# A change to a kernel

A Trainium2 kernel in raw Bass. Each change is traced through the code before it is run; then its result is given, and at the end why.

## The inputs

The reference program's inputs, by name, type and shape:

~~~text
L0_attn_x: float32 [2, 2048, 256]
L0_attn_W_attn: float32 [256, 768]
L0_attn_b_attn: float32 [768]
L0_attn_W_proj: float32 [256, 256]
L0_attn_b_proj: float32 [256]
L0_attn_omega: float32 [16, 128]
L0_ffn_Wg: float32 [4, 256]
L0_ffn_bg: float32 [4]
L0_ffn_Wi: float32 [1024, 256]
L0_ffn_Wo: float32 [256, 1024]
L0_ffn_A: float32 [4, 4, 256]
L0_ffn_B: float32 [4, 1024, 4]
L0_c: float32 [2, 256]
L0_wmod: float32 [256, 1536]
~~~

## The kernel

This version passes the check below. Parts that the changes do not touch are left out, as marked.

~~~python
from contextlib import ExitStack
import concourse.bass as bass
from concourse import mybir
P = 128
B, SEQ, C = 2, 2048, 256
H, DH, M = 16, 16, 128
F, E, R = 1024, 4, 4
T = 512
NT = T // P
KT = C // P
FT = F // P
NB = B * SEQ // T
BLOCKS_PER_ROW = SEQ // T
PAIRS = H // 2
# ... lines 15 to 22 stand in the diff
EPS_LN = 1e-5
EPS_DEN = 1e-6 * M
Q_SCALE = DH ** -0.5
TILES = 6
PAD = -3.0e38
ALU = mybir.AluOpType
ACT = mybir.ActivationFunctionType
AX = mybir.AxisListType
F32 = mybir.dt.float32
F32R = mybir.dt.float32r
BF16 = mybir.dt.bfloat16
CONSTS = {"ident": P, "causal": P, "headsum": VA, "prio": E}
class Signal:
    def __init__(self, sem, per):
        self.sem, self.per = sem, per
    def at(self, n, c):
        return n * self.per + c
# ... lines 40 to 46 stand in the diff
            return ctx.enter_context(nc.sbuf_tensor(name, shape, dt))
        def sig(name, per=0):
            return Signal(ctx.enter_context(nc.semaphore(name)), per)
        const = sb("const", [P, sum(CONSTS.values())])
        at, cols = 0, {}
        for name, width in CONSTS.items():
            cols[name] = const[:, at:at + width]
            at += width
        ident, causal, headsum, prio = (cols[name] for name in CONSTS)
        wa_r, wa_l = sb("wa_r", [P, KT, 3 * C], F32R), sb("wa_l", [P, KT, 3 * C], F32R)
        wi_r, wi_l = sb("wi_r", [P, KT, F], F32R), sb("wi_l", [P, KT, F], F32R)
        wo_t = sb("wo_t", [P, FT, C])
        wp = sb("wp", [P, KT, C])
# ... lines 60 to 70 stand in the diff
        mod2 = sb("mod2", [P, B, 3 * C + 2 * KT])
        mod1_now = sb("mod1_now", [P, 2 * KT])
        mod2_now = sb("mod2_now", [P, 3 * C])
# ... lines 74 to 86 stand in the diff
        phq = sb("phq", [P, 2, GROUP, T])
        phkT = sb("phkT", [P, 2, 2, T])
        am_phk = sb("am_phk", [P, 3, GROUP, T])
        am = am_phk[:, 0]
        prod_sb, oT_sb = sb("prod_sb", [P, NT, 2, P]), sb("oT_sb", [P, NT, P])
        s_sb = sb("s_sb", [P, NT, P])
        state = sb("state", [P, 2, GROUPS, P])
        den, rden = sb("den", [P, NT, GROUP]), sb("rden", [P, NT, GROUP])
# ... lines 95 to 101 stand in the diff
        ex, exo = sb("ex", [P, NT, E + 1]), sb("exo", [P, NT, E + 1])
        wsum, w1 = sb("wsum", [P, NT]), sb("w1", [P, NT])
        qk_sq = phq[:, 0]
        g, rho = phq[:, 1, 0:3], phq[:, 1, 3]
        yT = phkT[:, 0]
        r2, lg = am[:, 0:2], am[:, 2]
        h_f, qk_f = am_phk[:, 1, 0:2], am_phk[:, 1, 2:4]
        flat = lambda ap: ap.rearrange("p a t -> p (a t)")
        wmod_raw = [flat(phq[:, k])[:, 0:6 * C] for k in range(KT)]
        wa_raw = [flat(phkT[:, k])[:, 0:3 * C] for k in range(KT)]
# ... lines 112 to 117 stand in the diff
        ring = [bank(f"ring{i}") for i in range(4)]
        pa = [bank("pa0"), bank("pa1")]
        prod = ctx.enter_context(nc.psum_tensor("prod", [P, NT, 2, P], F32))
        pb = [prod[:, 2 * b:2 * b + 2].rearrange("p c k m -> p (c k m)") for b in range(2)]
        qk_bank = [pa[0], pa[1], ring[2], ring[3]]
        z_bank = [ring[2], ring[3], ring[0], ring[1]]
        ld_first, ld_late, ld_low = sig("ld_first"), sig("ld_late"), sig("ld_low")
        om_parts, om_moved = sig("om_parts"), sig("om_moved")
        set_vec, set_act, set_pe, set_pool = sig("set_vec"), sig("set_act"), sig("set_pe"), sig("set_pool")
        late_pe, late_vec, late_act = sig("late_pe"), sig("late_vec"), sig("late_act")
        x_loaded, tok_free = sig("x_loaded", 16), sig("tok_free", 1)
        ln1_vec, ln1_pool, hn_ready = sig("ln1_vec", 9), sig("ln1_pool", 2), sig("hn_ready", 4)
        hT_ps, hT_full, hT_parts = sig("hT_ps", 2), sig("hT_full", 2), sig("hT_parts", 4)
# ... lines 131 to 138 stand in the diff
        prod_ps, d_ps = sig("prod_ps", GROUPS), sig("d_ps", GROUPS)
        copied = [sig("copied0", GROUPS), sig("copied1", GROUPS)]
        s_step, read_ps = sig("s_step", (NT + 1) * GROUPS), sig("read_ps", GROUPS)
        oT_added, o_ps, y_step = sig("oT_added", GROUPS), sig("o_ps", GROUPS), sig("y_step", 3 * GROUPS)
        mod2_set = sig("mod2_set", 1)
        yT_ps, yT_done, prj_ps = sig("yT_ps", 2), sig("yT_done", 2), sig("prj_ps", 2)
        xr_loaded, xr_biased, x2_step = sig("xr_loaded", 16), sig("xr_biased", 1), sig("x2_step", 4)
        ln2_vec, ln2_pool, h2n_ready = sig("ln2_vec", 9), sig("ln2_pool", 2), sig("h2n_ready", 4)
        h2_ps, h2_full, h2_parts = sig("h2_ps", 2), sig("h2_full", 2), sig("h2_parts", 4)
        lg_ps, lg_done, lt_ps = sig("lg_ps", 1), sig("lg_done", 1), sig("lt_ps", 1)
        low_split, low_masked = sig("low_split", 2), sig("low_masked", 2)
        rt, rt_exp, mask_ps, rho_done = sig("rt", 24), sig("rt_exp", 1), sig("mask_ps", 3), sig("rho_done", 1)
        z1_ps, r1_done, z2_ps = sig("z1_ps", FT), sig("r1_done", FT), sig("z2_ps", FT)
        g_step, wo_mm, fin = sig("g_step", 2 * FT), sig("wo_mm", FT), sig("fin", 6)
        out_done = sig("out_done", 32)
# ... lines 154 to 156 left out
            return rows[n] if isinstance(n, int) else rows[bass.ds(n, 1)].rearrange("o p t c -> p (o t) c")
        def over_tiles(row, k):
            return row.rearrange("p (o w) -> p o w", o=1).broadcast_to([P, k, row.shape[1]])
        def last_bc(ap, k):
            return ap.broadcast_to([ap.shape[0], ap.shape[1], k])
        block = ctx.enter_context(nc.Block())
        @block.sync
        def _(sp):
            def move(dst, src):
                return sp.dma_start(dst.bitcast(F32), src.bitcast(F32))
            first = [
# ... lines 168 to 177 stand in the diff
            for dst, src in first:
                sp.dma_start(dst, src, allow_slow_non_contiguous=True).then_inc(ld_first.sem, 16)
            late = [(wi_raw[k].rearrange("p (t d) -> p t d", t=FT // 2),
                     wi.rearrange("(k t p) d -> k p t d", k=2, p=P)[k]) for k in range(2)]
            late += [(wo_raw[k], wo[k * P:(k + 1) * P, :]) for k in range(KT)]
            late += [(wp[:], w_proj.rearrange("(k p) n -> p k n", p=P))]
            late += [(lora_raw[:, :, e, :], lora_b[e].rearrange("(t p) r -> p t r", p=P)) for e in range(E)]
            assert len(late) == LATE_LOADS
            for dst, src in late:
                sp.dma_start(dst, src).then_inc(ld_late.sem, 16)
            sp.dma_start(xr[:], x_rows[0]).then_inc(xr_loaded.sem, 16)
            sp.wait_ge(set_pool.sem, 1)
            a_rows = lora_a.rearrange("e r d -> (e r) d")
            for q in range(3):
                sp.dma_start(low_raw[32 * q:32 * q + LORA, :], a_rows).then_inc(ld_low.sem, 16)
            sp.dma_start(low_raw[LOGIT_ROW:LOGIT_ROW + E, :], wg).then_inc(ld_low.sem, 16)
# ... lines 194 to 224 stand in the diff
                    wait(sp, fin, n, 3 * b + 3)
                    sp.dma_start(dst[:, 2 * b:2 * b + 2, :],
                                 tg[:, b, :].rearrange("p (t c) -> p t c", t=2)).then_inc(out_done.sem, 16)
            front_moves(0)
            with sp.Fori(0, NB - 1) as i:
                wait(sp, tok_free, i, 1)
                sp.dma_start(tok[:], block_rows(x_rows, i + 1)).then_inc(x_loaded.sem, 16)
                front_moves(i + 1)
                ffn_stores(i)
                sp.dma_start(xr[:], block_rows(x_rows, i + 1)).then_inc(xr_loaded.sem, 16)
            ffn_stores(NB - 1)
            wait(sp, out_done, NB, out_done.per)
        @block.tensor
        def _(pe):
            def split3(dst, w_r, w_l, v_r, v_l, first, last):
                pe.matmul(dst, w_r, v_r, start=first, stop=False)
                pe.matmul(dst, w_l, v_r, start=False, stop=False)
                return pe.matmul(dst, w_r, v_l, start=False, stop=last)
            def setup_mods():
                pe.wait_ge(ld_first.sem, 16 * FIRST_LOADS)
                pe.wait_ge(set_vec.sem, 4)
                for m, which in enumerate((1, 0, 4, 3)):
                    for half in range(KT):
                        col = (m * KT + half) * B
                        for k in range(KT):
                            pe.matmul(pa[0][:, col:col + B],
                                      wmod_raw[k][:, which * C + half * P:which * C + half * P + P],
                                      sT[:, k, :], start=k == 0, stop=k == KT - 1)
                for which, dst in ((2, pb[0]), (5, pb[1])):
                    for b in range(B):
                        for k in range(KT):
                            mm = pe.matmul(dst[:, b * C:(b + 1) * C], s_rep[:, k, b, :],
                                           wmod_raw[k][:, which * C:(which + 1) * C],
# ... lines 258 to 265 left out
            def qk(n, j):
                if j == 0:
                    wait(pe, hT_parts, n, 4)
                for k in range(KT):
                    w = slice(j * P, (j + 1) * P)
# ... lines 271 to 273 left out
            def norms(n):
                wait(pe, sq_ready, n, 4)
                for j in range(4):
                    mm = pe.matmul(pa[0][j * VA:(j + 1) * VA, :], headsum, qk_sq[:, j, :], start=True, stop=True)
                mm.then_inc(norm_mm.sem, 1)
            def values(n):
                for t in range(NT):
                    dst = pb[t // 2][:, t % 2 * C:(t % 2 + 1) * C]
                    tt = slice(t * P, (t + 1) * P)
                    for k in range(KT):
                        mm = split3(dst, h_r[:, k, tt], h_l[:, k, tt],
                                    wa_r[:, k, 2 * C:3 * C], wa_l[:, k, 2 * C:3 * C], k == 0, k == KT - 1)
                    if t % 2:
                        mm.then_inc(v_ps.sem, 1)
            def setup_late():
# ... lines 289 to 291 left out
                for k in range(KT):
                    for half in range(2):
                        for t in range(4):
                            mm = pe.transpose(ring[2 * k + half][:, t * P:(t + 1) * P],
                                              wi_raw[half][:, t * C + k * P:t * C + (k + 1) * P], ident)
# ... lines 297 to 305 left out
                pe.wait_ge(late_vec.sem, 2)
                for k in range(KT):
                    mm = pe.transpose(ring[0][:, k * P:(k + 1) * P], low_raw[:, k * P:(k + 1) * P], ident)
                mm.then_inc(late_pe.sem, 1)
                pe.wait_ge(set_pool.sem, 9)
                pe.wait_ge(late_vec.sem, 6)
                for half, src in enumerate((mk1, mk2)):
                    for t in range(4):
                        mm = pe.transpose(ring[1 + half][0:LROWS, t * P:(t + 1) * P], src[:, t, :], ident)
                    mm.then_inc(late_pe.sem, 1)
                pe.wait_ge(late_vec.sem, 12)
# ... lines 317 to 325 stand in the diff
                    if tile >= 4:
                        wait(pe, exp_done, n, tile - 3)
                    if k < 4:
                        mm = pe.matmul(dst[:], omega_x[:, k // 2 * M:(k // 2 + 1) * M], xq[:, k % 2, p, :],
                                       start=True, stop=True)
                    else:
                        for c in range(2):
                            t = (2 * (k - 4) + c) * P
                            mm = pe.matmul(dst[:, c * 2 * M:(c + 1) * 2 * M], xq[:, 1, p, t:t + P], omega_x[:],
                                           start=True, stop=True)
                    mm.then_inc(proj_ps.sem, 1)
            def scores(n, q, a):
# ... lines 338 to 340 left out
                for c in range(NT):
                    tt = slice(c * P, (c + 1) * P)
# ... lines 343 to 345 left out
            def products(n, gr):
# ... lines 347 to 350 left out
                wait(pe, am_done, n, GROUP * (gr + 1))
                wait(pe, exp_done, n, 2 * TILES * (gr + 1))
                for j in range(GROUP):
                    rows = slice(j * VA, (j + 1) * VA)
                    for c in range(NT):
                        both = am_phk[:, 0:2 + gr % 2:1 + gr % 2, j, c * P:(c + 1) * P]
                        mm = pe.matmul(prod[rows, c], v_ones[:, c, GROUP * gr + j, :], both, start=True, stop=True)
                mm.then_inc(prod_ps.sem, 1)
            def state_transpose(n, gr):
                for c in range(NT):
                    if c % 2 == 0:
                        wait(pe, copied[c // 2], n, gr + 1)
                    mm = pe.transpose(prod[:, c, 1, :], prod_sb[:, c, 1, :], ident)
                mm.then_inc(d_ps.sem, 1)
            def state_reads(n, gr):
                wait(pe, s_step, n, (NT + 1) * (gr + 1))
                for j in range(GROUP):
                    rows = slice(j * VA, (j + 1) * VA)
# ... lines 369 to 372 left out
            def out_transpose(n, gr):
                wait(pe, oT_added, n, gr + 1)
                for c in range(NT):
                    mm = pe.transpose(prod[:, c, 0, :], oT_sb[:, c, :], ident)
                mm.then_inc(o_ps.sem, 1)
            def attend(n, front_next):
# ... lines 379 to 387 left out
                for gr in range(GROUPS):
# ... lines 389 to 393 left out
                    elif front_next:
# ... lines 395 to 402 left out
                    if last and front_next:
# ... lines 404 to 416 left out
            def projection(n):
                wait(pe, yT_done, n, KT)
                for t in range(NT):
                    dst = (pa[1], ring[2])[t // 2][:, t % 2 * C:(t % 2 + 1) * C]
                    for k in range(KT):
                        mm = pe.matmul(dst, yT[:, k, t * P:(t + 1) * P], wp[:, k, :], start=k == 0, stop=k == KT - 1)
                    if t % 2:
                        mm.then_inc(prj_ps.sem, 1)
            def base(n, f):
# ... lines 426 to 429 left out
                w = slice(f * P, (f + 1) * P)
                for k in range(KT):
                    split3(z_bank[f % 4][:], wi_r[:, k, w], wi_l[:, k, w], h_r[:, k, :], h_l[:, k, :], k == 0, False)
            def ffn_head(n, front_next):
                wait(pe, h2n_ready, n, NT)
                for k, dst in enumerate((ring[3], ring[0])):
                    for t in range(NT):
                        mm = pe.transpose(dst[:, t * P:(t + 1) * P], tok[:, t, k * P:(k + 1) * P], ident)
# ... lines 438 to 446 left out
                if front_next:
                    wait(pe, norm_full, n + 1, 1)
                base(n, 1)
                rows = slice(LOGIT_ROW, LOGIT_ROW + E)
                for t in range(NT):
                    mm = pe.transpose(pa[0][:, t * E:(t + 1) * E], lg[rows, t * P:(t + 1) * P], ident[rows, rows])
                mm.then_inc(lt_ps.sem, 1)
                base(n, 2)
            def masks(n):
                for q, (src, w, need, dst) in enumerate(((mk1, LROWS, 18, pa[1]), (mk2, LROWS, 21, pb[0]),
                                                         (None, P, 22, pb[1]))):
                    wait(pe, rt, n, need)
                    for t in range(NT):
                        tile = src[:, t, :] if src is not None else r2[:, 0, t * P:(t + 1) * P]
                        mm = pe.transpose(dst[0:w, t * P:(t + 1) * P], tile, ident)
                    mm.then_inc(mask_ps.sem, 1)
            def experts(n):
                for f in range(FT + 3):
                    if f < FT:
# ... lines 466 to 479 stand in the diff
                        wait(pe, g_step, n, 2 * k + 2)
                        for t in range(NT):
                            mm = pe.matmul(pa[t // 2][:, t % 2 * C:(t % 2 + 1) * C], g[:, k % 3, t * P:(t + 1) * P],
                                           wo_t[:, k, :], start=k == 0 and t % 2 == 0, stop=k == FT - 1,
                                           skip_group_check=True)
                        mm.then_inc(wo_mm.sem, 1)
            setup_mods()
            transpose1(0)
            pe.wait_ge(set_vec.sem, SETUP_VEC)
            for j in range(4):
                qk(0, j)
# ... lines 491 to 493 left out
            pe.wait_ge(om_moved.sem, 16 * 7)
            pe.nop().then_inc(tok_free.sem, 1)
            def after_attend(n, front_next):
                if front_next:
# ... lines 498 to 500 left out
                if front_next:
                    norms(n + 1)
                projection(n)
                if front_next:
                    values(n + 1)
                ffn_head(n, front_next)
# ... lines 507 to 514 left out
        def _(act):
# ... lines 516 to 525 left out
            def front_qk(n, j):
                wait(act, qk_ps, n, j + 1)
                if j >= 2:
                    wait(act, qk_split, n, 2 * (j - 2) + 2)
                act.activation(qk_f[:, j % 2, :], qk_bank[j][:], ACT.Identity, bias=qk_bias[:, j:j + 1],
# ... lines 531 to 533 left out
            def front_norm(n):
                wait(act, norm_mm, n, 1)
                wait(act, qk_split, n, 6)
                act.activation(qk_f[:, 0, :], pa[0][:], ACT.Copy).then_inc(norm_full.sem, 1)
# ... lines 538 to 545 left out
            def features(n, q, tiles):
                for k in tiles:
# ... lines 548 to 550 left out
                    if k >= 4:
                        c = 2 * (k - 4) * P
                        dst = am_phk[:, 1 + slot, 2 * (q % 2):2 * (q % 2) + 2, c:c + 2 * P]\
                            .rearrange("p a (c m) -> p c a m", c=2)
                        src = ring[tile % 4][:].rearrange("p (c a m) -> p c a m", c=2, a=2)
                    else:
                        dst = (phq[:, slot, 2 * (q % 2) + k // 2, :], phkT[:, q % 2, k // 2, :])[k % 2]
                        src = ring[tile % 4][:]
                    act.activation(dst, src, ACT.Exp).then_inc(exp_done.sem, 1)
            def attend(n, front_next):
                for q in range(3):
                    features(n, q, range(TILES))
                for gr in range(GROUPS):
                    ahead = 2 * gr + 3
                    if ahead < PAIRS:
                        features(n, ahead, range(4))
                    wait(act, prod_ps, n, gr + 1)
                    act.activation(prod_sb[:, 0:2].rearrange("p c k m -> p (c k m)"), pb[0],
                                   ACT.Copy).then_inc(copied[0].sem, 1)
                    if ahead < PAIRS:
                        features(n, ahead, range(4, TILES))
                    if ahead + 1 < PAIRS:
                        features(n, ahead + 1, range(TILES))
                if front_next:
# ... lines 575 to 579 left out
            def ffn(n):
                for k, src in enumerate((ring[3], ring[0])):
                    wait(act, h2_ps, n, k + 1)
                    act.activation(h_f[:, k, :], src[:], ACT.Identity,
# ... lines 584 to 591 left out
                for f in range(FT):
# ... lines 593 to 595 left out
                    act.activation(g[:, f % 3, :], z_bank[f % 4][:], ACT.Relu).then_inc(r1_done.sem, 1)
# ... lines 597 to 603 left out
            def after_attend(n, front_next):
                if front_next:
# ... lines 606 to 608 left out
                if front_next:
# ... lines 610 to 617 left out
        def _(dve):
            setup_count = [0]
            def step(ins):
                setup_count[0] += 1
                ins.then_inc(set_vec.sem, 1)
                dve.wait_ge(set_vec.sem, setup_count[0])
            def setup():
                dve.wait_ge(set_act.sem, 1)
                step(dve.tensor_scalar(ex[:, 0, 0:KT * B], sT[:].rearrange("p k b -> p (k b)"), 1.0, None, ALU.add))
                step(dve.reciprocal(exo[:, 0, 0:KT * B], ex[:, 0, 0:KT * B]))
                step(dve.tensor_tensor(sT[:].rearrange("p k b -> p (k b)"), cT[:].rearrange("p k b -> p (k b)"),
# ... lines 629 to 639 stand in the diff
                dve.wait_ge(set_pe.sem, 1)
                cols_ps = pa[0][:, 0:8 * B].rearrange("p (m b) -> p b m", b=B)
                step(dve.tensor_scalar(mod1[:, :, 0:KT], cols_ps[:, :, 0:2], 1.0, None, ALU.add))
                step(dve.tensor_copy(mod1[:, :, KT:2 * KT], cols_ps[:, :, 2:4]))
                step(dve.tensor_scalar(mod2[:, :, 3 * C:3 * C + KT], cols_ps[:, :, 4:6], 1.0, None, ALU.add))
                step(dve.tensor_copy(mod2[:, :, 3 * C + KT:3 * C + 2 * KT], cols_ps[:, :, 6:8]))
                for q, src in enumerate(pb):
                    rows = src.rearrange("p (b c) -> p b c", b=B)
                    gate = mod2[:, :, q * C:(q + 1) * C]
                    tmp = y[:, 0:2, :]
                    step(dve.tensor_copy(tmp, rows))
                    step(dve.scalar_tensor_tensor(gate, tmp, -1.0, tmp, ALU.mult, ALU.max))
# ... lines 652 to 658 stand in the diff
                step(dve.memset(v_ones[:, :, :, DH:VA], 1.0))
                assert setup_count[0] == SETUP_VEC
            def statistics(n, src, vec):
                for t in range(NT):
                    dve.bn_stats(stats[:, t, :], src[:, t, :]).then_inc(vec.sem, 1)
                wait(dve, vec, n, NT)
                row = n // BLOCKS_PER_ROW
                row_mod1 = mod1[:, row, :] if isinstance(n, int) else \
                    mod1[:, bass.ds(row, 1), :].rearrange("p o c -> p (o c)")
                row_mod2 = mod2[:, row, 3 * C:] if isinstance(n, int) else \
                    mod2[:, bass.ds(row, 1), 3 * C:].rearrange("p o c -> p (o c)")
# ... lines 670 to 673 left out
            def normalize_apply(n, src, pool, ready):
                wait(dve, pool, n, 2)
                for t in range(NT):
                    dve.tensor_scalar(tok[:, t, :], src[:, t, :], mv[:, t, 0:1], rstd[:, t:t + 1],
                                      ALU.subtract, ALU.mult).then_inc(ready.sem, 1)
            def ln1_stats(n, first):
                if first:
                    dve.wait_ge(ld_first.sem, 16 * FIRST_LOADS)
                else:
                    wait(dve, x_loaded, n - 1, 16)
                statistics(n, tok, ln1_vec)
            def split_h(n, full, parts):
                for k in range(KT):
                    wait(dve, full, n, k + 1)
                    dve.tensor_copy(h_r[:, k, :], h_f[:, k, :]).then_inc(parts.sem, 1)
                    wait(dve, parts, n, 2 * k + 1)
                    dve.tensor_tensor(h_l[:, k, :], h_f[:, k, :], h_r[:, k, :].bitcast(F32),
# ... lines 691 to 701 stand in the diff
                dve.tensor_copy(norm_r[:], qk_f[:, 0, :]).then_inc(norm_split.sem, 1)
                wait(dve, norm_split, n, 1)
                dve.tensor_tensor(norm_l[:], qk_f[:, 0, :], norm_r[:].bitcast(F32),
                                  ALU.subtract).then_inc(norm_split.sem, 1)
            def values(n):
                for b in range(2):
                    wait(dve, v_ps, n, b + 1)
                    dve.tensor_tensor(v_ones[:, 2 * b:2 * b + 2, :, 0:DH],
                                      pb[b].rearrange("p (t h d) -> p t h d", t=2, d=DH),
                                      over_tiles(v_bias[:], 2).rearrange("p t (h d) -> p t h d", d=DH),
                                      ALU.add).then_inc(v_done.sem, 1)
            def setup_late():
                for k in range(KT):
                    for half in range(2):
                        q = 2 * k + half
                        dve.wait_ge(late_pe.sem, q + 1)
                        w = slice(half * T, (half + 1) * T)
                        dve.tensor_copy(wi_r[:, k, w], ring[q][:]).then_inc(late_vec.sem, 1)
                        dve.wait_ge(late_vec.sem, 2 * q + 1)
                        dve.tensor_tensor(wi_l[:, k, w], ring[q][:], wi_r[:, k, w].bitcast(F32),
                                          ALU.subtract).then_inc(late_vec.sem, 1)
                for half in range(2):
                    dve.wait_ge(late_pe.sem, 10 + half)
                    w = slice(half * T, (half + 1) * T)
                    dve.tensor_copy(lora_w[:, w], ring[1 + half][0:LROWS, :]).then_inc(late_vec.sem, 1)
                    dve.wait_ge(late_vec.sem, 9 + 2 * half)
                    dve.tensor_tensor(lora_w[32:64, w], ring[1 + half][32:64, :], lora_w[32:64, w].bitcast(F32),
                                      ALU.subtract).then_inc(late_vec.sem, 1)
            def causal_scores(n, q, a):
                wait(dve, a_ps, n, 2 * q + a + 1)
                dve.tensor_tensor(am[:, 2 * (q % 2) + a, :].rearrange("p (c t) -> p c t", c=NT),
                                  pa[a][:].rearrange("p (c t) -> p c t", c=NT),
                                  over_tiles(causal, NT), ALU.min).then_inc(am_done.sem, 1)
# ... lines 735 to 745 left out
            def add_reads(n, gr):
                wait(dve, read_ps, n, gr + 1)
                dve.tensor_tensor(oT_sb[:], prod_sb[:, :, 0, :], prod[:, :, 1, :], ALU.add).then_inc(oT_added.sem, 1)
            def divide(n, gr):
                wait(dve, o_ps, n, gr + 1)
                o = prod[:, :, 0, :].rearrange("p c (j d) -> p c j d", j=GROUP)
                dve.tensor_scalar(den[:], o[:, :, :, DH], EPS_DEN, None, ALU.add).then_inc(y_step.sem, 1)
# ... lines 753 to 755 left out
                dve.tensor_tensor(y[:, :, gr * GROUP * DH:(gr + 1) * GROUP * DH]
                                  .rearrange("p c (j d) -> p c j d", j=GROUP), o[:, :, :, 0:DH],
                                  rden[:].rearrange("p c (j o) -> p c j o", o=1).broadcast_to([P, NT, GROUP, DH]),
                                  ALU.mult).then_inc(y_step.sem, 1)
            def attend(n, front_next):
# ... lines 761 to 763 left out
                for gr in range(GROUPS):
# ... lines 765 to 767 left out
                    dve.tensor_copy(prod_sb[:, 2:4].rearrange("p c k m -> p (c k m)"), pb[1])\
# ... lines 769 to 775 left out
                    elif front_next:
# ... lines 777 to 781 left out
                    if front_next and gr == 0:
                        ln1_stats(n + 1, False)
                    if front_next and gr == 1:
                        normalize_apply(n + 1, tok, ln1_pool, hn_ready)
            def residual(n):
                wait(dve, out_done, n, out_done.per)
                wait(dve, mod2_set, n, 1)
                for b, src in enumerate((pa[1], ring[2])):
                    wait(dve, prj_ps, n, b + 1)
                    dve.tensor_tensor(tg[:, b, :].rearrange("p (t c) -> p t c", t=2),
                                      src[:].rearrange("p (t c) -> p t c", t=2),
                                      over_tiles(ga_now, 2), ALU.mult).then_inc(x2_step.sem, 1)
# ... lines 794 to 799 left out
            def router(n):
# ... lines 801 to 807 left out
                dve.tensor_copy(low[:], lg[0:LROWS]).then_inc(low_split.sem, 1)
                wait(dve, low_split, n, 1)
                dve.tensor_tensor(low[64:96, :], lg[64:96], low[64:96, :].bitcast(F32),
                                  ALU.subtract).then_inc(low_split.sem, 1)
# ... lines 812 to 814 left out
                col = lambda ap: last_bc(ap.rearrange("p (t o) -> p t o", o=1), E)
                link(dve.tensor_tensor(logit, pa[0][:, 0:NT * E].rearrange("p (t e) -> p t e", e=E),
                                       over_tiles(bg_row[:], NT), ALU.add))
                after()
                def first_of_largest(values, largest, one):
                    link(dve.tensor_tensor(eq, values, col(largest), ALU.is_equal))
                    after()
                    link(dve.tensor_tensor(pr, eq, over_tiles(prio, NT), ALU.mult))
# ... lines 823 to 830 left out
                link(dve.scalar_tensor_tensor(rest, one1, PAD, logit, ALU.mult, ALU.add))
# ... lines 832 to 834 left out
                link(dve.tensor_tensor(ex[:, :, 0:E], logit, col(m1), ALU.subtract))
                link(dve.tensor_tensor(ex[:, :, E], m2, m1, ALU.subtract))
                assert count[0] == 10
                first_of_largest(rest, m2, one2)
                link(dve.tensor_tensor(diff, one2, one1, ALU.subtract))
                after()
                for mk, one in ((mk1, one1), (mk2, diff)):
                    for q in range(3):
                        link(dve.tensor_copy(mk[:, :, 32 * q:32 * q + LORA].rearrange("p t (e r) -> p t e r", r=R),
                                             one.rearrange("p t (e o) -> p t e o", o=1)
                                             .broadcast_to([P, NT, E, R])))
                wait(dve, rt_exp, n, 1)
                dve.tensor_copy(r2[:, 0, :].rearrange("p (t m) -> p t m", t=NT), last_bc(exo[:, :, E:E + 1], P))\
# ... lines 848 to 857 stand in the diff
                for f in range(FT):
                    wait(dve, z2_ps, n, f + 1)
                    dve.scalar_tensor_tensor(r2[:, f % 2, :], z_bank[f % 4][:], 0.0, rho, ALU.max,
                                             ALU.mult).then_inc(g_step.sem, 1)
                    wait(dve, g_step, n, 2 * f + 1)
                    dve.tensor_tensor(g[:, f % 3, :], g[:, f % 3, :], r2[:, f % 2, :], ALU.add).then_inc(g_step.sem, 1)
            def finish(n):
                wait(dve, wo_mm, n, FT)
                for b in range(2):
                    for t in range(2):
                        dve.scalar_tensor_tensor(tg[:, b, t * C:(t + 1) * C], pa[b][:, t * C:(t + 1) * C],
                                                 w1[:, 2 * b + t:2 * b + t + 1], gb_now, ALU.mult,
                                                 ALU.mult).then_inc(fin.sem, 1)
                    wait(dve, fin, n, 3 * b + 2)
                    dve.tensor_tensor(tg[:, b, :], tg[:, b, :],
                                      xr[:, 2 * b:2 * b + 2, :].rearrange("p t c -> p (t c)"),
                                      ALU.add).then_inc(fin.sem, 1)
# ... lines 875 to 886 stand in the diff
            setup()
            ln1_first()
            split_h(0, hT_full, hT_parts)
            for j in range(4):
                split_qk(0, j)
            split_norm(0)
            values(0)
            setup_late()
            def after_attend(n, front_next):
                if front_next:
                    for j in range(4):
                        split_qk(n + 1, j)
                    split_norm(n + 1)
                residual(n)
# ... lines 901 to 907 stand in the diff
            attend(NB - 1, False)
            after_attend(NB - 1, False)
        @block.gpsimd
        def _(pool):
            def setup():
                pool.memset(low_raw, 0.0).then_inc(set_pool.sem, 1)
                pool.memset(mk1[:], 0.0).then_inc(set_pool.sem, 1)
                pool.memset(mk2[:], 0.0).then_inc(set_pool.sem, 1)
                pool.wait_ge(ld_late.sem, 16 * LATE_LOADS)
                pool.wait_ge(set_pool.sem, 3)
                for half, mk in enumerate((mk1, mk2)):
                    for q in range(3):
                        pool.tensor_copy(mk[:, :, 32 * q:32 * q + LORA],
                                         lora_raw[:, 4 * half:4 * half + 4].rearrange("p t e r -> p t (e r)"))\
# ... lines 922 to 927 left out
            def attend(n, front_next):
                row = n // BLOCKS_PER_ROW
                src = mod2[:, row, 0:3 * C] if isinstance(n, int) else \
                    mod2[:, bass.ds(row, 1), 0:3 * C].rearrange("p o c -> p (o c)")
                pool.tensor_copy(mod2_now[:], src).then_inc(mod2_set.sem, 1)
                if front_next:
                    rstd_of(n + 1, ln1_vec, ln1_pool)
            def residual(n):
# ... lines 936 to 938 left out
                pool.tensor_tensor(two, two, over_tiles(bpg_now, NT), ALU.add).then_inc(xr_biased.sem, 1)
# ... lines 940 to 951 left out
LATE_LOADS = 5 + E
SETUP_VEC = 4 + 2 * KT + 4 + 10 + 1 + 4
def constants():
# ... lines 955 to 958 left out
    headsum = np.zeros((P, VA), np.float32)
    for p in range(P):
        h = p // DH
        headsum[p, h % 2 * GROUP + h // 2] = 1
    prio = np.broadcast_to(np.arange(E, 0, -1, dtype=np.float32), (P, E))
    consts = np.concatenate([ident, causal, headsum, prio], 1)
    rows = np.zeros((4, 2 * M), np.float32)
    for part in range(2):
        for a in range(2):
            rows[2 * part + a, a * M:(a + 1) * M] = -0.5
    return {"consts": np.ascontiguousarray(consts), "norm_rows": rows}
_INS = ['L0_attn_x', 'L0_attn_W_attn', 'L0_attn_b_attn', 'L0_attn_W_proj', 'L0_attn_b_proj', 'L0_attn_omega',
        'L0_ffn_Wg', 'L0_ffn_bg', 'L0_ffn_Wi', 'L0_ffn_Wo', 'L0_ffn_A', 'L0_ffn_B', 'L0_c', 'L0_wmod',
        'consts', 'norm_rows']
def kernel(**inputs):
    import numpy as np
    import concourse.bacc as bacc
    from concourse.bass_utils import run_bass_kernel_spmd
    nc = bacc.Bacc("TRN2", target_bir_lowering=False, num_devices=1)
    inputs = {**inputs, **constants()}
    arrays, args = {}, []
    for name in _INS:
        a = np.ascontiguousarray(inputs[name])
# ... lines 982 to 987 stand in the diff
~~~

## The check

Each version is built for the chip and then run in the instruction-level simulator with its race detector on. The run must end, and the outputs must be finite and agree with the reference within bounds. A version can fail by a data race, a semaphore race, a deadlock, NaN or inf, wrong values, a read of memory that it has not written, or a refusal by the build. The simulator fills memory that was never written with NaN and refuses most reads of bytes that still belong to an earlier tile.

## Change 1, to the kernel above

~~~diff
--- before.py
+++ after.py
@@ -15,8 +15,8 @@
 GROUP = 4
 GROUPS = H // GROUP
 VA = P // GROUP
-HEAD_ROWS = 3 * DH
-XROWS = 2 * HEAD_ROWS + 4
+PAIR_ROWS = 2 * DH
+XROWS = 3 * PAIR_ROWS + 4
 LORA = E * R
 LROWS = 96
 LOGIT_ROW = 96
@@ -40,7 +40,7 @@
 def wait(eng, signal, n, c):
     eng.wait_ge(signal.sem, signal.at(n, c))
 def build(nc, x, w_attn, b_attn, w_proj, b_proj, omega, wg, bg, wi, wo, lora_a, lora_b, cond, wmod,
-          consts, norm_rows, out):
+          consts, norm_rows, out, parts_out, norms_out):
     ctx = ExitStack()
     with ctx:
         def sb(name, shape, dt=F32):
@@ -60,11 +60,10 @@
         low_t = sb("low_t", [P, KT, P])
         lora_w = sb("lora_w", [LROWS, F], F32R)
         omega_x = sb("omega_x", [XROWS, 2 * M], F32R)
-        om_f, om_r, om_l = sb("om_f", [DH, M]), sb("om_r", [DH, M], F32R), sb("om_l", [DH, M], F32R)
-        nrow_f, nrow_r = sb("nrow_f", [4, 2 * M]), sb("nrow_r", [4, 2 * M], F32R)
+        om_r, om_l = sb("om_r", [DH, M], F32R), sb("om_l", [DH, M], F32R)
+        nrow_r = sb("nrow_r", [4, 2 * M], F32R)
         qk_bias = sb("qk_bias", [P, 4])
         v_bias = sb("v_bias", [P, C])
-        bp_row = sb("bp_row", [P, C])
         bg_row = sb("bg_row", [P, E])
         neg_half, eps = sb("neg_half", [P, NT]), sb("eps", [P, NT])
         mod1 = sb("mod1", [P, B, 2 * KT])
@@ -74,13 +73,12 @@
         mod2_cols = sb("mod2_cols", [P, 2 * KT])
         ga_now, gb_now, bpg_now = (mod2_now[:, k * C:(k + 1) * C] for k in range(3))
         cT, sT = sb("cT", [P, KT, B]), sb("sT", [P, KT, B])
-        lora_raw = sb("lora_raw", [P, FT, E, R])
         tok = sb("tok", [P, NT, C])
         xr = sb("xr", [P, NT, C])
         stats, mv = sb("stats", [P, NT, 6]), sb("mv", [P, NT, 2])
         var_eps, rstd = sb("var_eps", [P, NT]), sb("rstd", [P, NT])
         h_r, h_l = sb("h_r", [P, KT, T], F32R), sb("h_l", [P, KT, T], F32R)
-        qk_r, qk_l = sb("qk_r", [P, 2, T], F32R), sb("qk_l", [P, 2, T], F32R)
+        qk_r, qk_l = sb("qk_r", [P, 4, T], F32R), sb("qk_l", [P, 4, T], F32R)
         norm_r, norm_l = sb("norm_r", [P, T], F32R), sb("norm_l", [P, T], F32R)
         xq = sb("xq", [XROWS, 2, PAIRS, T], F32R)
         v_ones = sb("v_ones", [P, NT, H, VA])
@@ -95,7 +93,7 @@
         y = sb("y", [P, NT, C])
         tg = sb("tg", [P, 2, 2 * C])
         low = sb("low", [LROWS, T], F32R)
-        low1, low2 = sb("low1", [LROWS, T], F32R), sb("low2", [LROWS, T], F32R)
+        low1, low2 = norm_r[0:LROWS], norm_l[0:LROWS]
         mk1, mk2 = sb("mk1", [P, NT, LROWS]), sb("mk2", [P, NT, LROWS])
         route = sb("route", [P, 8, NT, E])
         rmax = sb("rmax", [P, 4, NT])
@@ -112,6 +110,8 @@
         wi_raw = [flat(am_phk[:, 2, 2 * k:2 * k + 2]) for k in range(2)]
         wo_raw = [flat(am[:, 2 * k:2 * k + 2]) for k in range(KT)]
         low_raw = tg[:, 1, 0:C]
+        om_f, nrow_f, bp_row = y[0:DH, 2, 0:M], y[0:4, 3, 0:2 * M], flat(oT_sb[:])[:, 0:C]
+        lora_raw = prod_sb[:, 0, 0, :].rearrange("p (t e r) -> p t e r", t=FT, e=E)
         s_rep = tg[:].rearrange("p b n -> p (b n)")[:, 0:KT * B * P].rearrange("p (k b m) -> p k b m", k=KT, b=B)
         def bank(name):
             return ctx.enter_context(nc.psum_tensor(name, [P, 512], F32))
@@ -131,8 +131,7 @@
         qk_ps, qk_full, sq_ready = sig("qk_ps", 4), sig("qk_full", 4), sig("sq_ready", 4)
         qk_split = sig("qk_split", 8)
         norm_mm, norm_full, norm_split = sig("norm_mm", 1), sig("norm_full", 1), sig("norm_split", 2)
-        moved = [sig("moved0", 2 * 24 * 16), sig("moved1", 2 * 24 * 16)]
-        norm_moved = sig("norm_moved", 16 * 16)
+        qk_out, norm_out, moved = sig("qk_out", 4 * 16), sig("norm_out", 2 * 16), sig("moved", 10 * 16)
         v_ps, v_done = sig("v_ps", 2), sig("v_done", 2)
         proj_ps, exp_done = sig("proj_ps", PAIRS * TILES), sig("exp_done", PAIRS * TILES)
         a_ps, am_done = sig("a_ps", H), sig("am_done", H)
@@ -168,10 +167,10 @@
                 (const[:], consts), (tok[:], x_rows[0]),
                 (wa_raw[0], w_attn[0:P, :]), (wa_raw[1], w_attn[P:C, :]),
                 (wmod_raw[0], wmod[0:P, :]), (wmod_raw[1], wmod[P:C, :]),
-                (om_f[:], omega), (nrow_f[:], norm_rows),
+                (om_f, omega), (nrow_f, norm_rows),
                 (qk_bias[:], b_attn[0:2 * C].rearrange("(j p) -> p j", p=P)),
                 (v_bias[:], b_attn[2 * C:3 * C].rearrange("(o c) -> o c", o=1).broadcast_to([P, C])),
-                (bp_row[:], b_proj.rearrange("(o c) -> o c", o=1).broadcast_to([P, C])),
+                (bp_row, b_proj.rearrange("(o c) -> o c", o=1).broadcast_to([P, C])),
                 (bg_row[:], bg.rearrange("(o c) -> o c", o=1).broadcast_to([P, E])),
             ] + [(cT[:, k, :], cond[:, k * P:(k + 1) * P].rearrange("b p -> p b")) for k in range(KT)]
             assert len(first) == FIRST_LOADS
@@ -194,31 +193,34 @@
             sp.wait_ge(om_parts.sem, 4)
             for a in range(2):
                 for k, part in enumerate((om_r, om_l, om_r)):
-                    row = a * HEAD_ROWS + k * DH
+                    row = k * PAIR_ROWS + a * DH
                     move(omega_x[row:row + DH, a * M:(a + 1) * M], part[:]).then_inc(om_moved.sem, 16)
-            move(omega_x[2 * HEAD_ROWS:XROWS, :], nrow_r[:]).then_inc(om_moved.sem, 16)
+            move(omega_x[3 * PAIR_ROWS:XROWS, :], nrow_r[:]).then_inc(om_moved.sem, 16)
             sp.sem_inc(out_done.sem, out_done.per)
             def front_moves(n):
-                for j in range(4):
-                    kind, half = j // 2, j % 2
-                    for part in range(2):
-                        wait(sp, qk_split, n, 2 * j + part + 1)
-                        src = (qk_r, qk_l)[part]
-                        for h in range(PAIRS):
-                            pair, a = half * 4 + h // 2, h % 2
-                            for k in ((0, 1), (2,))[part]:
-                                row = a * HEAD_ROWS + k * DH
-                                move(xq[row:row + DH, kind, pair, :],
-                                     src[h * DH:(h + 1) * DH, j % 2, :]).then_inc(moved[j % 2].sem, 16)
+                for kind in range(2):
+                    tiles = slice(2 * kind, 2 * kind + 2)
+                    wait(sp, qk_split, n, 4 * kind + 4)
+                    for part, src in enumerate((qk_r, qk_l)):
+                        sp.dma_start(parts_out[part, tiles].rearrange("j p t -> p j t"),
+                                     src[:, tiles, :].bitcast(F32)).then_inc(qk_out.sem, 16)
                 wait(sp, norm_split, n, 2)
                 for part, src in enumerate((norm_r, norm_l)):
-                    for j in range(4):
-                        kind, half = j // 2, j % 2
-                        for a in range(2):
-                            row = 2 * HEAD_ROWS + 2 * part + a
-                            p0 = j * VA + a * GROUP
-                            move(xq[row:row + 1, kind, half * GROUP:(half + 1) * GROUP, :],
-                                 src[p0:p0 + GROUP, :]).then_inc(norm_moved.sem, 16)
+                    sp.dma_start(norms_out[part], src[:].bitcast(F32)).then_inc(norm_out.sem, 16)
+                for kind in range(2):
+                    wait(sp, qk_out, n, 32 * kind + 32)
+                    for k, part in enumerate((0, 0, 1)):
+                        src = parts_out[part, 2 * kind:2 * kind + 2].rearrange("j (i r) t -> r (j i) t", r=PAIR_ROWS)
+                        sp.dma_start(xq[k * PAIR_ROWS:(k + 1) * PAIR_ROWS, kind].bitcast(F32),
+                                     src).then_inc(moved.sem, 16)
+                wait(sp, norm_out, n, 32)
+                for part in range(2):
+                    row = 3 * PAIR_ROWS + 2 * part
+                    for a in range(2):
+                        src = norms_out[part].rearrange("(j r) t -> r j t", r=VA)[a * GROUP:(a + 1) * GROUP]
+                        sp.dma_start(xq[row + a:row + a + 1].rearrange("o k (f i) t -> o (k f) i t", f=2).bitcast(F32),
+                                     src.rearrange("i j t -> j i t").rearrange("(o j) i t -> o j i t", o=1))\
+                            .then_inc(moved.sem, 16)
             def ffn_stores(n):
                 dst = block_rows(out_rows, n)
                 for b in range(2):
@@ -317,9 +319,7 @@
                 pe.wait_ge(late_act.sem, 5)
             def features(n, p):
                 if p == 0:
-                    wait(pe, moved[0], n, moved[0].per)
-                    wait(pe, moved[1], n, moved[1].per)
-                    wait(pe, norm_moved, n, norm_moved.per)
+                    wait(pe, moved, n, moved.per)
                 for k in range(TILES):
                     tile = p * TILES + k
                     dst = ring[tile % 4]
@@ -466,14 +466,14 @@
                         if f == 0:
                             wait(pe, low_masked, n, 2)
                         w = slice(f * P, (f + 1) * P)
-                        pe.matmul(z_bank[f % 4][:], lora_w[:, w], low1[:], start=False,
+                        pe.matmul(z_bank[f % 4][:], lora_w[:, w], low1, start=False,
                                   stop=True).then_inc(z1_ps.sem, 1)
                     if 3 <= f + 2 < FT:
                         base(n, f + 2)
                     if 1 <= f <= FT:
                         wait(pe, r1_done, n, f)
                         w = slice((f - 1) * P, f * P)
-                        pe.matmul(z_bank[(f - 1) % 4][:], lora_w[:, w], low2[:], start=False, stop=True,
+                        pe.matmul(z_bank[(f - 1) % 4][:], lora_w[:, w], low2, start=False, stop=True,
                                   skip_group_check=True).then_inc(z2_ps.sem, 1)
                     if f >= 3:
                         k = f - 3
@@ -629,11 +629,11 @@
                                        exo[:, 0, 0:KT * B], ALU.mult))
                 step(dve.tensor_copy(s_rep.rearrange("p k b m -> p (k b) m"),
                                      last_bc(sT[:].rearrange("p k (b o) -> p (k b) o", o=1), P)))
-                dve.tensor_copy(om_r[:], om_f[:]).then_inc(om_parts.sem, 1)
-                dve.tensor_copy(nrow_r[:], nrow_f[:]).then_inc(om_parts.sem, 1)
+                dve.tensor_copy(om_r[:], om_f).then_inc(om_parts.sem, 1)
+                dve.tensor_copy(nrow_r[:], nrow_f).then_inc(om_parts.sem, 1)
                 dve.memset(omega_x[:].bitcast(F32), 0.0).then_inc(om_parts.sem, 1)
                 dve.wait_ge(om_parts.sem, 1)
-                dve.tensor_tensor(om_l[:], om_f[:], om_r[:].bitcast(F32), ALU.subtract).then_inc(om_parts.sem, 1)
+                dve.tensor_tensor(om_l[:], om_f, om_r[:].bitcast(F32), ALU.subtract).then_inc(om_parts.sem, 1)
                 for k in range(KT):
                     step(dve.tensor_copy(wa_r[:, k, :], wa_raw[k]))
                     step(dve.tensor_tensor(wa_l[:, k, :], wa_raw[k], wa_r[:, k, :].bitcast(F32), ALU.subtract))
@@ -652,7 +652,7 @@
                     step(dve.tensor_scalar(gate, gate, 0.25, None, ALU.max))
                     step(dve.tensor_scalar(tmp, tmp, 0.0, 2.0, ALU.is_ge, ALU.mult))
                     step(dve.scalar_tensor_tensor(gate, tmp, -1.0, gate, ALU.add, ALU.mult))
-                step(dve.tensor_tensor(mod2[:, :, 2 * C:3 * C], mod2[:, :, 0:C], over_tiles(bp_row[:], B), ALU.mult))
+                step(dve.tensor_tensor(mod2[:, :, 2 * C:3 * C], mod2[:, :, 0:C], over_tiles(bp_row, B), ALU.mult))
                 step(dve.memset(neg_half[:], -0.5))
                 step(dve.memset(eps[:], EPS_LN))
                 step(dve.memset(state[:], 0.0))
@@ -691,11 +691,9 @@
                                       ALU.subtract).then_inc(parts.sem, 1)
             def split_qk(n, j):
                 wait(dve, qk_full, n, j + 1)
-                if j >= 2:
-                    wait(dve, moved[j % 2], n, 24 * 16)
-                dve.tensor_copy(qk_r[:, j % 2, :], qk_f[:, j % 2, :]).then_inc(qk_split.sem, 1)
+                dve.tensor_copy(qk_r[:, j, :], qk_f[:, j % 2, :]).then_inc(qk_split.sem, 1)
                 wait(dve, qk_split, n, 2 * j + 1)
-                dve.tensor_tensor(qk_l[:, j % 2, :], qk_f[:, j % 2, :], qk_r[:, j % 2, :].bitcast(F32),
+                dve.tensor_tensor(qk_l[:, j, :], qk_f[:, j % 2, :], qk_r[:, j, :].bitcast(F32),
                                   ALU.subtract).then_inc(qk_split.sem, 1)
             def split_norm(n):
                 wait(dve, norm_full, n, 1)
@@ -848,10 +846,12 @@
                    .then_inc(rt.sem, 1)
                 dve.tensor_reduce(wsum[:], exo[:, :, 0:E], AX.X, ALU.add).then_inc(rt.sem, 1)
                 return count
-            def mask_low(n):
+            def mask_low(n, front_next):
+                if front_next:
+                    wait(dve, norm_out, n + 1, 32)
                 for q, (dst, src) in enumerate(((low1, pa[1]), (low2, pb[0]))):
                     wait(dve, mask_ps, n, q + 1)
-                    dve.tensor_tensor(dst[:], low[:].bitcast(F32), src[0:LROWS, :],
+                    dve.tensor_tensor(dst, low[:].bitcast(F32), src[0:LROWS, :],
                                       ALU.mult).then_inc(low_masked.sem, 1)
             def experts(n):
                 wait(dve, rho_done, n, 1)
@@ -875,12 +875,12 @@
             def ffn(n):
                 statistics(n, xr, ln2_vec)
                 normalize_apply(n, xr, ln2_pool, h2n_ready)
-            def ffn_rest(n):
+            def ffn_rest(n, front_next):
                 split_h(n, h2_full, h2_parts)
                 router(n)
                 wait(dve, rt, n, 23)
                 dve.reciprocal(w1[:], wsum[:]).then_inc(rt.sem, 1)
-                mask_low(n)
+                mask_low(n, front_next)
                 experts(n)
                 finish(n)
             ln1_first = lambda: (ln1_stats(0, True), normalize_apply(0, tok, ln1_pool, hn_ready))
@@ -901,7 +901,7 @@
                 ffn(n)
                 if front_next:
                     values(n + 1)
-                ffn_rest(n)
+                ffn_rest(n, front_next)
             with dve.Fori(0, NB - 1) as i:
                 attend(i, True)
                 after_attend(i, True)
@@ -982,6 +982,8 @@
         arrays[f"in_{name}"] = a
         args.append(nc.dram_tensor(f"in_{name}", a.shape, mybir.dt.from_np(a.dtype), kind="ExternalInput").ap())
     out = nc.dram_tensor("out_x", (B, SEQ, C), F32, kind="ExternalOutput").ap()
-    build(nc, *args, out)
+    parts_out = nc.dram_tensor("qk_parts", (2, 4, P, T), F32, kind="Internal").ap()
+    norms_out = nc.dram_tensor("norm_parts", (2, P, T), F32, kind="Internal").ap()
+    build(nc, *args, out, parts_out, norms_out)
     r = run_bass_kernel_spmd(nc, [arrays], core_ids=[0])
     return r.results[0]["out_x"]
~~~

### Trace

1. The hunks in order.
 - Constants: `PAIR_ROWS = 32` replaces `HEAD_ROWS = 48`; `XROWS` stays 100.
 - `build` gains `parts_out` and `norms_out`.
 - Buffers: `om_f`, `nrow_f`, `bp_row`, `lora_raw`, `low1` and `low2` lose their own storage; `qk_r`/`qk_l` go from two tiles to four.
 - Aliases into `norm_r`, `norm_l`, `y`, `oT_sb` and `prod_sb`.
 - Semaphores: `qk_out` (64), `norm_out` (32) and `moved` (160) replace `moved[0]`, `moved[1]` and `norm_moved`.
 - Sync: new `omega_x` rows; `front_moves` goes through DRAM.
 - PE: one wait on `moved`; operands `low1`, `low2`.
 - Vector: `split_qk` uses slot `j` and loses its wait; `mask_low` gains a wait on `norm_out`; `front_next` is threaded through.
 - Host: two Internal DRAM tensors.

2. Space, bytes per partition. Growth: `qk_r`, `qk_l` add 2 × 2 × 2048 = 8192. Removed: `om_f` 512, `nrow_f` 1024, `bp_row` 1024, `lora_raw` 512, `low1`/`low2` 4096, together 7168. Net +1024. All `sb` lines are printed, so the total can be formed.
 - const 1168, wa 12288, wi 16384, wo 8192, wp 2048: 40080.
 - low_t 1024, lora_w 4096, omega_x 1024, om_r/om_l 1024, nrow_r 1024: 48272.
 - Biases, eps, mod1, mod2 and the mod copies, cT/sT: 10432, giving 58704.
 - tok, xr 8192, statistics 160, h 8192, qk 16384, norm 4096, xq 32768, v_ones 8192: 136688.
 - phq 16384, phkT 8192, am_phk 24576, prod_sb 4096, oT 2048, s 2048, state 4096, den/rden 128: 198256.
 - y 4096, tg 4096, low 2048, mk 3072, routing 768: 212336.

 The Trainium skill's SBUF page gives about 208 KiB usable. That leaves about 500 bytes. Rounding each small tensor up to 32 bytes adds about 200. It fits, narrowly.

3. Setup aliases. Does setup scratch overwrite `om_f` or `nrow_f` in `y`? `tmp = y[:, 0:2, :]` uses tiles 0 and 1; `om_f` is in tile 2 and `nrow_f` in tile 3. `bp_row` is 256 of the 512 columns of `oT_sb`, read by the vector engine in setup before `add_reads` writes there. `lora_raw` is `prod_sb[:, 0, 0, :]`, 128 = 8·4·4 columns. Its reader is gpsimd, after `ld_late`; PE has `pe.wait_ge(set_pool.sem, 9)` in `setup_late`, and the scalar engine writes `prod_sb[:, 0:2]` only after `prod_ps`, which PE raises later, in `attend`. Closed by those two waits.

4. Row layout. `omega_x` rows `k*32 + a*16` hold om_r, om_l, om_r; the norm rows start at 96, and 96 + 4 = 100. In `xq`, k = 0, 1, 2 take parts 0, 0, 1, so the products are r·r, r·l and l·r, as before. With `"j (i r) t -> r (j i) t"`, r = 32 gives i = h // 2 and r = (h % 2)·16 + d; pair = 4j + i, equal to the old `half * 4 + h // 2`. The j stride, 128·512, is four times the i stride, 32·512, so the merge is regular. Seven `om_moved` increments still meet `16 * 7`.

5. Norm rows. `headsum` puts head h of tile j at row 32j + 4(h % 2) + h // 2. The source slice takes rows 4a to 4a+3 as i, with j outside, shape [1, 4, 4, 512]. The destination `"o k (f i) t -> o (k f) i t"` is also [1, 4, 4, 512], where k f is j. The values land where the old moves put them. No partition is stepped by a later dimension.

6. Reuse of `norm_r` as `low1`. Can `mask_low(n)` overwrite block n+1's norms before they are stored? `wait(dve, norm_out, n + 1, 32)` is the value 32(n+1) + 32, all increments through that block, and both of its stores must have ended. In the last block no front runs, and the stores of `NB - 1` were awaited one pass earlier. The next `split_norm` follows `experts`, which waits for every `z2_ps`, so PE has finished with `low1` and `low2`. Closed. Is there a cycle? Sync issues the norm stores after `norm_split`, raised before `residual`; nothing there needs `mask_low`. No cycle.

7. The PE count on `moved`. Two kinds × three loads = 6, plus two parts × two a = 4: 10 DMAs, 160. PE waits for 160(n+1), the full count. `qk_split` waits for 4 and 8 match two increments per tile. With four slots, j = 2 no longer overwrites j = 0, so the removed wait is not missed for that reason. The rewrite of `qk_r` in the next block follows PE's wait on `moved`, which follows the sync waits on `qk_out`.

8. `qk_out`. The issue order for block 0 is: wait `qk_split` 4; store part 0 and part 1 of tiles 0:2, each `+16`; wait `qk_split` 8; store part 0 and part 1 of tiles 2:4, each `+16`; wait `norm_split` 2; two norm stores on `norm_out`. Only then comes `wait(sp, qk_out, n, 32 * kind + 32)`, with kind 0 at value 32. Does 32 prove that the two kind-0 stores have landed? Between the kind-0 stores and the kind-1 stores the only wait is on `qk_split`, which the vector engine raises; it says nothing of the DMAs. So four DMAs, 64 increments in all, may be in flight on one semaphore when 32 is awaited.

9. The Trainium skill's DMA page states that completion is not FIFO per issuing engine, and that when two DMAs in flight share one semaphore, early engine completions of the later one can fill the count. Here 32 can be met by both kind-1 stores, or by a mixture such as 12 + 12 + 4 + 4 engine increments. The three kind-0 loads from `parts_out[part, 0:2]` could then read DRAM that a store has not finished writing. The kind-1 wait at 64 is the full count and is sound.

10. Does anything else order the first wait? `norm_split` is raised by the vector engine and has no tie to the stores; both kinds go on the SP queue, which gives no completion order. In block n the values are 64n + 32 and 64n + 64, and the same four stores are outstanding at the first one. `moved`, `norm_out` (awaited at 32, its full count) and `out_done` have no such partial wait. The old code used separate `moved[0]` and `moved[1]`, and the j = 2 moves were issued only after `wait(dve, moved[j % 2], n, 24 * 16)` had let `split_qk(2)` run, so its partial count was gated.

11. DRAM reuse across blocks. Stores of block n+1 to `parts_out` wait for `qk_split` of n+1, which comes after `attend(n)` on the vector engine; that depends on PE having passed `moved` of block n, so the earlier loads have ended. No conflict there.

12. Weighing. Space, layout, aliases and the `norm_r` reuse close. The one fault is the partial wait on `qk_out` at 32 while 64 increments are outstanding, met in the first `front_moves(0)`. It does not depend on data, and it is a wait that different increments can meet. Unordered DRAM access is its consequence, so a data race report is the second possibility. The forecast is a semaphore race.

Verdict before the run: it fails with a semaphore race (chance of passing: 9 in 100).

### Result

The version failed with a semaphore race.

~~~text
SemaphoreRace: SP (I-100) waits for semaphore $127 qk_out >= 32, which can be met by SP (I-91) (incremented it to 16), SP (I-92) (incremented it to 32) and also by SP (I-94) (incremented it to 48), SP (I-95) (incremented it to 64): on hardware the wait may pass after either.
~~~

## Trying a fix

Steps 8 and 9 found this. The wait is `32 * kind + 32` at kind 0. I-91 and I-92 are the kind-0 stores (16, 32), I-94 and I-95 the kind-1 stores (48, 64). The repair must await the full 64 before any load from `parts_out`; no further semaphore is needed.

~~~diff
--- before.py
+++ after.py
@@ -209,5 +209,5 @@
                     sp.dma_start(norms_out[part], src[:].bitcast(F32)).then_inc(norm_out.sem, 16)
                 for kind in range(2):
-                    wait(sp, qk_out, n, 32 * kind + 32)
+                    wait(sp, qk_out, n, qk_out.per)
                     for k, part in enumerate((0, 0, 1)):
                         src = parts_out[part, 2 * kind:2 * kind + 2].rearrange("j (i r) t -> r (j i) t", r=PAIR_ROWS)
~~~

All four stores of a block are issued before the wait, so 64(n + 1) can be met only when all have landed. The next block's stores are issued on the same queue after that wait. The repeat at kind 1 is harmless, and no store to `parts_out` needs a load of its own block, so no cycle arises. Space is unchanged. What remains is a fault hidden behind the first: the narrow space is already past the build, while the DRAM views and the `norm_r` reuse are untested. Chance of passing: 88 in 100.

The patched version passed the check.

The pass confirms that the count of 64 removes the reported race, with the rest of the change in place; the patched version was not run on a chip. The fault is cured with more order than needed: the kind-0 loads now also wait for the kind-1 stores, and that overlap is given up. "The repair must await the full 64" is too strong: a semaphore per kind, awaited at 32, would also do.

## Why change 1 failed

The rule that decides comes from the Trainium skill's DMA page: completion is not FIFO per issuing engine, and DMAs in flight on one semaphore can fill each other's count.

Before the change, the partial count of 24 * 16 on `moved[j % 2]` was safe: the vector engine awaited it before `split_qk` could release the later moves on that semaphore.

The fault can matter on a chip: the DMA page reports stale data read after such a wait. Stale data in `xq` was not observed here, since the failing version was not run on a chip.

The trace in hindsight. The forecast was right. Step 8 decided it and step 9 supplied the rule; both hold. Step 2's byte total recounts to 212336, leaving about 500 of about 212,800, from `sb` lines that stand in the printed code or the diff. The patched version's pass settles in the simulator the doubts on row layout and aliases, which it keeps. The data race of step 12 is the same fault's consequence, and the repair removes it.

To carry over. When several DMAs share one semaphore, check that each wait asks for the full count of everything that may be in flight on it. A partial count needs an ordered gate before the later DMAs, or a semaphore of its own.
